# Per-convolution split of the crossed-weight copies: semaphores, SP transfer order, TensorE waits and the early VectorE copies

A Trainium2 kernel in raw Bass, reviewed for correctness before it was run.

## The reference

~~~python
import numpy as np
import jax
import jax.numpy as jnp
def _softmax(x, axis=-1):
    return jax.nn.softmax(x, axis=axis)
def _gelu(x):
    return jax.nn.gelu(x, approximate=True)
def _silu(x):
    return jax.nn.silu(x)
def _sigmoid(x):
    return jax.nn.sigmoid(x)
def _layernorm(x, axis=-1, eps=1e-05):
    m = jnp.mean(x, axis=axis, keepdims=True)
    v = jnp.var(x, axis=axis, keepdims=True)
    return (x - m) / jnp.sqrt(v + eps)
def _scatter_add(tgt, idx, src, axis=0):
    return tgt.at[idx].add(src)
def _segment_sum(src, seg, n):
    return jax.ops.segment_sum(src, seg, n)
kernel_name = 'mk_conv_preact_d1_conv_nchw64_r2_bae7de'
def setup_inputs(seed: int=0):
    np.random.seed(seed)
    _w = jnp.asarray
    def _rec_inputs():
        import jax
        import jax.numpy as jnp
        _gk = jax.random.key(seed)
        x = -9.26e-05 + 0.9999 * jax.random.normal(jax.random.fold_in(_gk, 1), (16, 32, 96, 96), jnp.float32)
        return x
    x = _rec_inputs()
    def _L0_conv_setup():
        import jax, jax.numpy as jnp
        import numpy as np
        NUM_FEAT = 32
        N_EXPERTS = 7
        RES_SCALE = 1.0
        def _conv2d_same(x_nchw, w_oihw, b):
            y = jax.lax.conv_general_dilated(x_nchw, w_oihw, window_strides=(1, 1), padding='SAME', dimension_numbers=('NCHW', 'OIHW', 'NCHW'))
            return y + b[None, :, None, None]
        key = jax.random.key(seed)
        ks = jax.random.split(key, 12)
        B, C, H, W = (16, NUM_FEAT, 96, 96)
        s = 0.05
        inp = {'x': jax.random.normal(ks[0], (B, C, H, W), jnp.float32), 'conv1_w': jax.random.normal(ks[1], (C, C, 3, 3), jnp.float32) * s, 'conv1_b': jax.random.normal(ks[2], (C,), jnp.float32) * s, 'conv2_w': jax.random.normal(ks[3], (C, C, 3, 3), jnp.float32) * s, 'conv2_b': jax.random.normal(ks[4], (C,), jnp.float32) * s, 'experts_w1': jax.random.normal(ks[5], (N_EXPERTS, C, C, 3, 3), jnp.float32) * s, 'experts_b1': jax.random.normal(ks[6], (N_EXPERTS, C), jnp.float32) * s, 'experts_w2': jax.random.normal(ks[7], (N_EXPERTS, C, C, 3, 3), jnp.float32) * s, 'experts_b2': jax.random.normal(ks[8], (N_EXPERTS, C), jnp.float32) * s, 'gate_w': jax.random.normal(ks[9], (N_EXPERTS, C), jnp.float32) * (1.0 / np.sqrt(C)), 'gate_b': jax.random.normal(ks[10], (N_EXPERTS,), jnp.float32) * 0.01}
        return inp
    _L0_conv_all = _L0_conv_setup()
    _L0_conv_in = {k: v for k, v in _L0_conv_all.items() if k in ('conv1_w', 'conv1_b', 'conv2_w', 'conv2_b', 'experts_w1', 'experts_b1', 'experts_w2', 'experts_b2', 'gate_w', 'gate_b')}
    del _L0_conv_all
    return {'x': x, 'L0_conv_conv1_w': _L0_conv_in['conv1_w'], 'L0_conv_conv1_b': _L0_conv_in['conv1_b'], 'L0_conv_conv2_w': _L0_conv_in['conv2_w'], 'L0_conv_conv2_b': _L0_conv_in['conv2_b'], 'L0_conv_experts_w1': _L0_conv_in['experts_w1'], 'L0_conv_experts_b1': _L0_conv_in['experts_b1'], 'L0_conv_experts_w2': _L0_conv_in['experts_w2'], 'L0_conv_experts_b2': _L0_conv_in['experts_b2'], 'L0_conv_gate_w': _L0_conv_in['gate_w'], 'L0_conv_gate_b': _L0_conv_in['gate_b']}
def reference(x, L0_conv_conv1_w, L0_conv_conv1_b, L0_conv_conv2_w, L0_conv_conv2_b, L0_conv_experts_w1, L0_conv_experts_b1, L0_conv_experts_w2, L0_conv_experts_b2, L0_conv_gate_w, L0_conv_gate_b):
    import jax
    import jax.numpy as jnp
    def _L0_conv_ref(x, conv1_w, conv1_b, conv2_w, conv2_b, experts_w1, experts_b1, experts_w2, experts_b2, gate_w, gate_b):
        import jax, jax.numpy as jnp
        import numpy as np
        NUM_FEAT = 32
        N_EXPERTS = 7
        RES_SCALE = 1.0
        def _conv2d_same(x_nchw, w_oihw, b):
            y = jax.lax.conv_general_dilated(x_nchw, w_oihw, window_strides=(1, 1), padding='SAME', dimension_numbers=('NCHW', 'OIHW', 'NCHW'))
            return y + b[None, :, None, None]
        identity = x
        pooled = x.mean(axis=(-2, -1))
        gate = jax.nn.softmax(pooled @ gate_w.T + gate_b)
        kw1 = jnp.einsum('be,eoihw->boihw', gate, experts_w1) + conv1_w
        kb1 = gate @ experts_b1 + conv1_b
        kw2 = jnp.einsum('be,eoihw->boihw', gate, experts_w2) + conv2_w
        kb2 = gate @ experts_b2 + conv2_b
        per_sample = jax.vmap(lambda xi, wi, bi: _conv2d_same(xi[None], wi, bi)[0])
        out1 = jax.nn.relu(per_sample(x, kw1, kb1))
        out2 = per_sample(out1, kw2, kb2)
        return identity + out2 * RES_SCALE
    def _gn(v, G=32, eps=1e-05):
        B_, C_, H_, W_ = v.shape
        g = v.reshape(B_, G, C_ // G, H_, W_)
        m = jnp.mean(g, axis=(2, 3, 4), keepdims=True)
        s = jnp.var(g, axis=(2, 3, 4), keepdims=True)
        return ((g - m) / jnp.sqrt(s + eps)).reshape(v.shape)
    def _ln_c(v, eps=1e-06):
        m = jnp.mean(v, axis=1, keepdims=True)
        s = jnp.var(v, axis=1, keepdims=True)
        return (v - m) / jnp.sqrt(s + eps)
    def _ln_t(v, eps=1e-05):
        m = jnp.mean(v, axis=-1, keepdims=True)
        s = jnp.var(v, axis=-1, keepdims=True)
        return (v - m) / jnp.sqrt(s + eps)
    def _to_tokens(v):
        B_, C_, H_, W_ = v.shape
        return v.reshape(B_, C_, H_ * W_).transpose(0, 2, 1)
    def _from_tokens(t, like):
        B_, C_, H_, W_ = like.shape
        return t.transpose(0, 2, 1).reshape(B_, C_, H_, W_)
    x = x + _L0_conv_ref(_gn(x), L0_conv_conv1_w, L0_conv_conv1_b, L0_conv_conv2_w, L0_conv_conv2_b, L0_conv_experts_w1, L0_conv_experts_b1, L0_conv_experts_w2, L0_conv_experts_b2, L0_conv_gate_w, L0_conv_gate_b)
    return x
_drawn_inputs = setup_inputs
def setup_inputs(seed=0):
    import zlib
    import numpy as np
    out = dict(_drawn_inputs(seed))
    spreads = {}
    factors = {'L0_conv_conv1_b': 3.598,
     'L0_conv_experts_b1': 8.0,
     'L0_conv_experts_b2': 5.905,
     'L0_conv_gate_w': 64.0,
     'L0_conv_gate_b': 36.976}
    for name, (base, spread) in spreads.items():
        noise = np.random.default_rng([zlib.crc32(name.encode()), seed]).standard_normal(out[name].shape)
        drawn = base * np.exp(spread * noise) if base else spread * noise
        out[name] = jnp.asarray(drawn.astype(out[name].dtype))
    for name, factor in factors.items():
        out[name] = (out[name] * factor).astype(out[name].dtype)
    return out
~~~

## The kernel before

This version passed the check below.

~~~python
from contextlib import ExitStack
import concourse.bass as bass
from concourse import mybir
F32 = mybir.dt.float32
F16 = mybir.dt.float16
ALU = mybir.AluOpType
ACT = mybir.ActivationFunctionType
AX_X = mybir.AxisListType.X
P = 128
EPS = 1e-5
WS = 16.0
HS = 0.25
STRAIGHT, CROSSED = 0, 1
HI, LO = 0, 1
PRODUCTS = ((HI, HI), (HI, LO), (LO, HI))
WSETS = 3
RING = 6
LAPS = 2
EARLY = 2
WARM = 7
PARTS = 4
class Sample:
    def __init__(self, i, c):
        self.i, self.c = i, c
    def plus(self, n):
        return Sample(self.i, self.c + n)
    @property
    def number(self):
        return self.i * RING + self.c
    @property
    def parity(self):
        return self.c % 2
    @property
    def ring(self):
        return self.c % RING
    @property
    def lap(self):
        return self.i + self.c // RING
    def known(self, value):
        return isinstance(self.i, int) and self.number == value
    def at_least(self, value):
        if not isinstance(self.i, int):
            assert self.c >= value or self.c + (LAPS - 1) * RING < value
        return self.c >= value
def build(nc, x, w1, b1, w2, b2, ew1, eb1, ew2, eb2, gw, gb, out):
    N, C, H, W = x.shape
    E = ew1.shape[0]
    G = P // C
    NB = H // G
    NS = NB + 1
    RP = W + 2
    GRP = 5
    SPG = NS // GRP
    PIX = NB * W
    TAPS = 3 * 2 * C
    E1 = E + 1
    assert G == 4 and NS == GRP * SPG and SPG * W <= 512 and E1 == 8
    STAT = 6
    SC = PIX // STAT
    LOAD = 16 * G
    STORE = 2 * LOAD
    ctx = ExitStack()
    with ctx:
        def sb(name, shape, dt=F32):
            return ctx.enter_context(nc.sbuf_tensor(name, shape, dt))
        def sem(name):
            return ctx.enter_context(nc.semaphore(name))
        img = [sb(f"img{i}", [P, NB, W]) for i in range(RING)]
        xh = [sb(f"xh{i}", [P, NB, W]) for i in range(2)]
        a1 = [sb(f"a1_{i}", [P, 2, NB, RP], F16) for i in range(2)]
        c1 = [sb(f"c1_{i}", [P, 2, NS, RP], F16) for i in range(2)]
        a2 = [sb(f"a2_{i}", [P, 2, NS, RP], F16) for i in range(2)]
        c2 = [sb(f"c2_{i}", [P, 2, NB, RP], F16) for i in range(2)]
        hid = [sb(f"hid{i}", [P, SPG, W]) for i in range(2)]
        natural = sb("natural", [P, 2, 2, C * 9])
        padded = sb("padded", [P, 2, 2, 3, 5, C])
        bank = sb("bank", [P, E1, 2, TAPS + 1])
        mix = sb("mix", [P, 2, 2, TAPS + 1])
        wts = [[sb(f"wts{i}_{k}", [P, 2, 2, TAPS], F16) for k in range(2)] for i in range(WSETS)]
        small = sb("small", [32, G, C])
        table = sb("table", [P, 3 * E + 2])
        gbias = sb("gbias", [P, E])
        ident = sb("ident", [P, P])
        pick = sb("pick", [P, C])
        same = sb("same", [P, P])
        row = sb("row", [P, G, 2])
        triples = [sb(f"triples{i}", [P, G, 3]) for i in range(2)]
        ones = sb("ones", [P, P])
        free = sb("free", [1, RING])
        minus_half = sb("minus_half", [P, 1])
        bias_scales = sb("bias_scales", [P, 2])
        stats = [sb(f"stats{i}", [P, STAT, 6]) for i in range(RING)]
        mv = [sb(f"mv{i}", [P, 2]) for i in range(RING)]
        col = [sb(f"col{i}", [P, 16]) for i in range(RING)]
        logit = [sb(f"logit{i}", [P, E]) for i in range(RING)]
        expo = [sb(f"expo{i}", [P, E]) for i in range(RING)]
        gwp = [sb(f"gwp{i}", [P, E]) for i in range(RING)]
        gate = [sb(f"gate{i}", [P, E]) for i in range(RING)]
        VEPS, RSTD, NBIAS, RS1, RB, B1, B2, POOLED, NMAX, ESUM, RSUM, MEAN, VAR, SCALED = range(14)
        pg = [ctx.enter_context(nc.psum_tensor(f"pg{i}", [P, 512], F32)) for i in range(GRP)]
        pstat = ctx.enter_context(nc.psum_tensor("pstat", [P, 512], F32))
        pgate = ctx.enter_context(nc.psum_tensor("pgate", [P, 512], F32))
        pset = ctx.enter_context(nc.psum_tensor("pset", [P, 512], F32))
        x_in = [sem(f"x_in{i}") for i in range(RING)]
        crossed1 = [sem(f"crossed1_{i}") for i in range(RING)]
        crossed1_high = [sem(f"crossed1_high{i}") for i in range(EARLY)]
        crossed2 = sem("crossed2")
        stored = [sem(f"stored{i}") for i in range(RING)]
        x_half = [sem(f"x_half{i}") for i in range(EARLY)]
        w_in = [sem(f"w_in{v}") for v in range(2)]
        s_in = sem("s_in")
        ident_ok = sem("ident_ok")
        table_ok = sem("table_ok")
        pads_ok = sem("pads_ok")
        rim_ok = sem("rim_ok")
        small_ok = sem("small_ok")
        table_ps = sem("table_ps")
        padded_ok = [sem(f"padded_ok{v}") for v in range(2)]
        wt_ps = sem("wt_ps")
        wt_act = sem("wt_act")
        wt_dve = sem("wt_dve")
        mv_ok = sem("mv_ok")
        rows_ps = sem("rows_ps")
        veps_ok = sem("veps_ok")
        coef_ok = sem("coef_ok")
        xh_ok = sem("xh_ok")
        hi1_ok = sem("hi1_ok")
        lo1_ok = sem("lo1_ok")
        gwp_ok = sem("gwp_ok")
        gate_ps = sem("gate_ps")
        logit_ok = sem("logit_ok")
        expo_ok = sem("expo_ok")
        bias_ok = sem("bias_ok")
        mix_step = sem("mix_step")
        mix_ok = sem("mix_ok")
        whi_ok = sem("whi_ok")
        w_ok = sem("w_ok")
        w_crossed = [sem(f"w_crossed{i}") for i in range(RING)]
        res_ok = sem("res_ok")
        conv1_ps = sem("conv1_ps")
        hid_ok = sem("hid_ok")
        lo2_ok = sem("lo2_ok")
        conv2_ps = sem("conv2_ps")
        fin_ok = sem("fin_ok")
        dve_link = sem("dve_link")
        pool_link = sem("pool_link")
        class Link:
            def __init__(self, eng, s):
                self.eng, self.sem, self.base, self.n = eng, s, 0, 0
            def __call__(self, ins):
                ins.then_inc(self.sem, 1)
                self.n += 1
                self.eng.wait_ge(self.sem, self.base + self.n)
        def halves(t):
            return t[0:P // 2], t[P // 2:P]
        def g_parity(s, g):
            return (s.c * GRP + g) % 2
        def early(t):
            return isinstance(t.i, int) and t.number < EARLY
        def run(step, s, offset, first, *args):
            t = s.plus(offset)
            if not isinstance(t.i, int):
                assert t.c >= first and t.c + (LAPS - 1) * RING < N
                step(t, *args)
            elif first <= t.number < N:
                step(t, *args)
        def schedule(slot, begin, last):
            for s in range(begin, last + 1):
                slot(Sample(0, s))
        block = ctx.enter_context(nc.Block())
        @block.sync
        def _(sp):
            xv = x.rearrange("n c (k g) w -> n g c k w", g=G)
            ov = out.rearrange("n c (k g) w -> n g c k w", g=G)
            def load(t):
                if early(t):
                    for arrived, b0 in ((x_half[t.ring], 0), (x_in[t.ring], NB // 2)):
                        for g in range(G):
                            sp.dma_start(img[t.ring][g * C:(g + 1) * C, b0:b0 + NB // 2, :],
                                         xv[t.number, g, :, b0:b0 + NB // 2, :]).then_inc(arrived, 16)
                    return
                if not isinstance(t.i, int) or t.at_least(RING):
                    sp.wait_ge(stored[t.ring], STORE * (t.lap + 1))
                for g in range(G):
                    sp.dma_start(img[t.ring][g * C:(g + 1) * C, :, :],
                                 xv[t.number, g]).then_inc(x_in[t.ring], 16)
            def store(t, half):
                if t.known(N - 1):
                    pieces = (((0, 2), (2, 3)), ((3, 4), (4, GRP)))[half]
                else:
                    pieces = (((0, 3),), ((3, GRP),))[half]
                for g0, g1 in pieces:
                    b0, b1 = g0 * SPG, min(g1 * SPG, NB)
                    sp.wait_ge(fin_ok, t.number * GRP + g1)
                    for g in range(G):
                        sp.dma_start(ov[t.number, g, :, b0:b1, :],
                                     img[t.ring][g * C:(g + 1) * C, b0:b1, :]).then_inc(stored[t.ring], 16)
            def cross1(t):
                if early(t):
                    parts = ((hi1_ok, HI, LO, crossed1_high[t.ring]), (lo1_ok, LO, 2, crossed1[t.ring]))
                else:
                    parts = ((lo1_ok, HI, 2, crossed1[t.ring]),)
                for ready, p0, p1, done in parts:
                    sp.wait_ge(ready, t.number + 1)
                    for half, d0 in ((0, 0), (1, 1)):
                        sp.dma_start(halves(c1[t.parity])[half][:, p0:p1, d0:d0 + NB, :].rearrange("p a b w -> p a (b w)"),
                                     halves(a1[t.parity])[half][:, p0:p1].rearrange("p a b w -> p a (b w)")
                                     ).then_inc(done, 16)
            def cross_weights(t):
                sp.wait_ge(w_ok, t.number + 1)
                st, cr = wts[t.c % WSETS][STRAIGHT], wts[t.c % WSETS][CROSSED]
                for a, b in ((0, 1), (1, 0)):
                    sp.dma_start(halves(cr)[a].rearrange("p v a b -> p (v a b)"),
                                 halves(st)[b].rearrange("p v a b -> p (v a b)")).then_inc(w_crossed[t.ring], 16)
            load(Sample(0, 0))
            load(Sample(0, 1))
            load(Sample(0, 2))
            cross1(Sample(0, 0))
            load(Sample(0, 3))
            cross1(Sample(0, 1))
            def slot(s):
                run(load, s, 2, 4)
                run(cross_weights, s, 0, 2)
                run(store, s, -2, 0, 0)
                run(store, s, -2, 0, 1)
                run(cross1, s, 1, 2)
            schedule(slot, 1, 17)
            for b in range(RING):
                images = len(range(b, N, RING)) + (2 if b == (N - 1) % RING else 1)
                sp.wait_ge(stored[b], STORE * images)
        @block.tensor
        def _(pe):
            pe.wait_ge(ident_ok, 1)
            def transpose_table():
                pe.wait_ge(small_ok, 1)
                nc.tensor.transpose(pset[:, 0:32], small[:, :, :].rearrange("p g c -> p (g c)"),
                                    ident[0:32, 0:32]).then_inc(table_ps, 1)
            def transpose_kernels(n):
                v, eg, part = n // 4, n // 2 % 2, n % 2
                if n % 4 == 0:
                    pe.wait_ge(padded_ok[v], 1)
                if n >= 4:
                    pe.wait_ge(wt_act if n % 2 == 0 else wt_dve, (n - 4) // 2 + 1)
                for j in range(3):
                    kw, row = divmod(part * 3 + j, 2)
                    last = nc.tensor.transpose(
                        pg[n % 4][:, j * P:(j + 1) * P],
                        padded[:, v, eg, kw, 1 - row:5 - row, :].rearrange("p h c -> p (h c)"),
                        ident[:, :])
                last.then_inc(wt_ps, 1)
            def warm_up():
                pe.wait_ge(whi_ok, 1)
                for _ in range(WARM):
                    nc.tensor.matmul(pset[:, P:2 * P], ident[:, :], same[:, :], start=True, stop=True)
            def wait_low_part(s):
                pe.wait_ge(lo1_ok, s.number + 1)
                pe.wait_ge(crossed1[s.ring], 32 * (s.lap + 1))
            def gather_rows(t):
                pe.wait_ge(mv_ok, t.number + 1)
                for h0, h1 in ((0, P // 2), (P // 2, P)):
                    last = nc.tensor.matmul(pstat[h0:h1, 0:3 * G], same[:, h0:h1],
                                            triples[t.parity][:, :, :].rearrange("p g a -> p (g a)"),
                                            start=True, stop=True)
                last.then_inc(rows_ps, 1)
            def logits(t):
                pe.wait_ge(gwp_ok, t.number + 1)
                if not t.known(0):
                    pe.wait_ge(logit_ok, t.number)
                for h0, h1 in ((0, P // 2), (P // 2, P)):
                    last = nc.tensor.matmul(pgate[h0:h1, 0:E], ones[:, h0:h1], gwp[t.ring][:, :],
                                            start=True, stop=True)
                last.then_inc(gate_ps, 1)
            def products(v, s, g, pairs, *sides):
                for image, weight in pairs:
                    if early(s) and v == 0 and g == 0 and image == LO:
                        wait_low_part(s)
                    for kw in range(3):
                        for side, (kind, tile, b0, nb, at) in enumerate(sides):
                            last = nc.tensor.matmul(
                                pg[g][side * 64:side * 64 + 64, at:at + nb * W].rearrange("p (b w) -> p b w", w=W),
                                wts[s.c % WSETS][kind][:, v, weight, kw * 64:(kw + 1) * 64],
                                tile[:, image, b0:b0 + nb, kw:kw + W],
                                start=(image, weight, kw) == (HI, HI, 0),
                                stop=(image, weight, kw) == (*PRODUCTS[-1], 2))
                return last
            def conv1_sides(s, g):
                lo = g * SPG
                skip = 1 if g == 0 else 0
                return ((STRAIGHT, a1[s.parity], lo - 1 + skip, SPG - skip, skip * W),
                        (CROSSED, c1[s.parity], lo, SPG, 0))
            def conv1_group(s, g):
                if g == 0:
                    pe.wait_ge(w_crossed[s.ring], 32 * (s.lap + 1))
                    if early(s):
                        pe.wait_ge(crossed1_high[s.ring], 32)
                    else:
                        wait_low_part(s)
                if s.at_least(2):
                    pe.wait_ge(fin_ok, (s.number - 2) * GRP + g + 1)
                else:
                    pe.wait_ge(hid_ok, g + 1)
                products(0, s, g, PRODUCTS, *conv1_sides(s, g)).then_inc(conv1_ps, 1)
            def first_conv1():
                s = Sample(0, 0)
                pe.wait_ge(w_crossed[0], 32)
                pe.wait_ge(crossed1_high[0], 32)
                pe.wait_ge(wt_act, 4)
                pe.wait_ge(wt_dve, 4)
                for g in range(GRP):
                    products(0, s, g, PRODUCTS[:2], *conv1_sides(s, g))
                for g in range(GRP):
                    products(0, s, g, PRODUCTS[2:], *conv1_sides(s, g)).then_inc(conv1_ps, 1)
            def conv2_group(s, g):
                if g == 0:
                    pe.wait_ge(lo2_ok, (s.number + 1) * GRP)
                    pe.wait_ge(crossed2, s.number + 1)
                    pe.wait_ge(rim_ok, s.number + 1)
                if s.at_least(N - 1):
                    pe.wait_ge(fin_ok, (s.number - 1) * GRP + g + 1)
                else:
                    pe.wait_ge(hid_ok, (s.number + 1) * GRP + g + 1)
                n = min(SPG, NB - g * SPG)
                products(1, s, g, PRODUCTS,
                      (CROSSED, c2[s.parity], g * SPG, n, 0),
                      (STRAIGHT, a2[s.parity], g * SPG + 1, n, 0)).then_inc(conv2_ps, 1)
            for n in range(8):
                transpose_kernels(n)
            gather_rows(Sample(0, 0))
            transpose_table()
            logits(Sample(0, 0))
            gather_rows(Sample(0, 1))
            logits(Sample(0, 1))
            warm_up()
            first_conv1()
            conv1_group(Sample(0, 1), 0)
            gather_rows(Sample(0, 2))
            conv1_group(Sample(0, 1), 1)
            conv1_group(Sample(0, 1), 2)
            conv1_group(Sample(0, 1), 3)
            logits(Sample(0, 2))
            def slot(s):
                run(conv1_group, s, 0, 2, 0)
                run(conv1_group, s, 0, 2, 1)
                run(conv1_group, s, 0, 2, 2)
                run(conv1_group, s, 0, 2, 3)
                run(gather_rows, s, 2, 3)
                run(conv1_group, s, 0, 1, 4)
                run(conv2_group, s, -1, 0, 0)
                run(conv2_group, s, -1, 0, 1)
                run(logits, s, 2, 3)
                run(conv2_group, s, -1, 0, 2)
                run(conv2_group, s, -1, 0, 3)
                run(conv2_group, s, -1, 0, 4)
            schedule(slot, 1, 16)
        @block.scalar
        def _(act):
            def load_kernels():
                for v, ew, bw in ((0, ew1, w1), (1, ew2, w2)):
                    kernels = ew.rearrange("e o c h w -> (e o) (c h w)")
                    act.dma_start(natural[:, v, 0, :], kernels[0:P, :]).then_inc(w_in[v], 16)
                    act.dma_start(natural[0:(E - 4) * C, v, 1, :], kernels[P:E * C, :]).then_inc(w_in[v], 16)
                    act.dma_start(natural[(E - 4) * C:P, v, 1, :],
                                  bw.rearrange("o c h w -> o (c h w)")).then_inc(w_in[v], 16)
            def copy_kernels(n):
                v, eg, part = n // 4, n // 2 % 2, n % 2
                act.wait_ge(wt_ps, n + 1)
                nc.scalar.mul(bank[:, 4 * eg:4 * eg + 4, v, part * 96:part * 96 + 96]
                              .rearrange("p e (j o) -> p e j o", j=3),
                              pg[n % 4][:, 0:3 * P].rearrange("p (j e o) -> p e j o", j=3, e=4),
                              WS).then_inc(wt_act, 1)
            def normalise(t):
                c = col[t.ring]
                act.wait_ge(coef_ok, t.number + 1)
                if t.at_least(2):
                    act.wait_ge(lo1_ok, t.number - 1)
                nc.scalar.activation(xh[t.parity][:, :, :], img[t.ring][:, :, :], ACT.Identity,
                                     bias=c[:, NBIAS:NBIAS + 1], scale=c[:, RSTD:RSTD + 1]).then_inc(xh_ok, 1)
            def high_rows(t, b0, b1):
                c = col[t.ring]
                return nc.scalar.activation(a1[t.parity][:, HI, b0:b1, 1:1 + W], img[t.ring][:, b0:b1, :],
                                            ACT.Identity, bias=c[:, NBIAS:NBIAS + 1], scale=c[:, RSTD:RSTD + 1])
            def high_part(t):
                act.wait_ge(coef_ok, t.number + 1)
                if t.at_least(2):
                    act.wait_ge(conv1_ps, (t.number - 1) * GRP)
                else:
                    act.wait_ge(pads_ok, 1)
                high_rows(t, 0, NB).then_inc(hi1_ok, 1)
            def exponentials(t):
                act.wait_ge(logit_ok, t.number + 1)
                c = col[t.ring]
                nc.scalar.activation(expo[t.ring][:, :], logit[t.ring][:, :], ACT.Exp,
                                     bias=c[:, NMAX:NMAX + 1],
                                     accum_out=c[:, ESUM:ESUM + 1]).then_inc(expo_ok, 1)
            def weights_high(t):
                act.wait_ge(mix_ok, t.number + 1)
                if t.at_least(WSETS):
                    act.wait_ge(conv2_ps, (t.number - WSETS + 1) * GRP)
                nc.scalar.copy(wts[t.c % WSETS][STRAIGHT][:, :, HI, :],
                               mix[:, E % 2, :, 0:TAPS]).then_inc(whi_ok, 1)
            def hidden(s, g):
                c = col[s.ring]
                act.wait_ge(conv1_ps, s.number * GRP + g + 1)
                if not (s.known(0) and g < 2):
                    act.wait_ge(lo2_ok, s.number * GRP + g - 1)
                if g == 0 and s.at_least(2):
                    act.wait_ge(conv2_ps, (s.number - 1) * GRP)
                elif g == 0:
                    act.wait_ge(pads_ok, 2)
                j0, j1 = g * SPG, (g + 1) * SPG
                for o in (hid[g_parity(s, g)][:, :, :], a2[s.parity][:, HI, j0:j1, 1:1 + W]):
                    last = nc.scalar.activation(
                        o, pg[g][:, 0:SPG * W].rearrange("p (b w) -> p b w", w=W), ACT.Relu,
                        bias=c[:, B1:B1 + 1], scale=HS / WS)
                last.then_inc(hid_ok, 1)
            def cross2(t, half):
                def copy(p0, p1, b0, b1, first):
                    d, a = (k[t.parity][p0:p1, :, :, :].rearrange("p a b w -> p a (b w)").bitcast(F32) for k in (c2, a2))
                    r = RP // 2
                    return nc.scalar.copy(d[:, :, b0 * r:b1 * r], a[:, :, (b0 + first) * r:(b1 + first) * r])
                if half == 0:
                    act.wait_ge(lo2_ok, (t.number + 1) * GRP)
                    if t.at_least(2):
                        act.wait_ge(conv2_ps, (t.number - 1) * GRP)
                    copy(0, P // 2, 0, NB, 1)
                else:
                    copy(P - C, P, 0, 1, 0)
                    copy(P // 2, P, 1, NB, 0).then_inc(crossed2, 1)
            load_kernels()
            for n in range(0, 8, 2):
                copy_kernels(n)
            act.wait_ge(coef_ok, 1)
            act.wait_ge(pads_ok, 1)
            high_rows(Sample(0, 0), 0, NB // 2)
            exponentials(Sample(0, 0))
            high_rows(Sample(0, 0), NB // 2, NB).then_inc(hi1_ok, 1)
            normalise(Sample(0, 0))
            weights_high(Sample(0, 0))
            exponentials(Sample(0, 1))
            high_part(Sample(0, 1))
            normalise(Sample(0, 1))
            weights_high(Sample(0, 1))
            def slot(s):
                run(hidden, s, 0, 0, 0)
                run(hidden, s, 0, 0, 1)
                run(hidden, s, 0, 0, 2)
                run(hidden, s, 0, 0, 3)
                run(normalise, s, 2, 2)
                run(hidden, s, 0, 0, 4)
                run(weights_high, s, 1, 2)
                run(high_part, s, 2, 2)
                run(cross2, s, 0, 0, 0)
                run(cross2, s, 0, 0, 1)
                run(exponentials, s, 2, 2)
            schedule(slot, 0, 15)
        @block.vector
        def _(dve):
            link = Link(dve, dve_link)
            nc.vector.memset(ones[:, :], 1.0)
            nc.vector.memset(padded[:, :, :, :, 0:5:4, :].rearrange("p v e k h c -> p (v e k) h c"), 0.0)
            def statistics(t):
                if early(t):
                    dve.wait_ge(x_half[t.ring], LOAD)
                else:
                    dve.wait_ge(x_in[t.ring], LOAD * (t.lap + 1))
                flat = img[t.ring][:, :, :].rearrange("p b w -> p (b w)")
                for j in range(STAT):
                    if early(t) and j == STAT // 2:
                        dve.wait_ge(x_in[t.ring], LOAD)
                    last = nc.vector.bn_stats(stats[t.ring][:, j, :], flat[:, j * SC:(j + 1) * SC])
                link(last)
            def aggregate(t):
                link(nc.vector.bn_aggr(mv[t.ring][:, :], stats[t.ring][:, :, :].rearrange("p a b -> p (a b)")))
                pair = mv[t.ring][:, :].rearrange("p (o a) -> p o a", o=1).to_broadcast([P, G, 2])
                nc.vector.tensor_tensor(triples[t.parity][:, :, 1:3], row[:, :, :], pair, ALU.mult).then_inc(mv_ok, 1)
            def channel_moments(t):
                c = col[t.ring]
                dve.wait_ge(rows_ps, t.number + 1)
                link(nc.vector.bn_aggr(c[:, MEAN:VAR + 1], pstat[:, 0:3 * G]))
                nc.vector.tensor_scalar(c[:, VEPS:VEPS + 1], c[:, VAR:VAR + 1], EPS, None,
                                        ALU.add).then_inc(veps_ok, 1)
            def softmax_in(t):
                c = col[t.ring]
                dve.wait_ge(gate_ps, t.number + 1)
                link(nc.vector.scalar_tensor_tensor(out=logit[t.ring][:, :], in0=pgate[:, 0:E],
                                                    scalar=1.0 / G, in1=gbias[:, :],
                                                    op0=ALU.mult, op1=ALU.add))
                nc.vector.tensor_reduce(c[:, NMAX:NMAX + 1], logit[t.ring][:, :], AX_X, ALU.max,
                                        negate=True).then_inc(logit_ok, 1)
            def softmax_out(t):
                c = col[t.ring]
                dve.wait_ge(expo_ok, t.number + 1)
                link(nc.vector.reciprocal(c[:, RSUM:RSUM + 1], c[:, ESUM:ESUM + 1]))
                link(nc.vector.tensor_scalar(gate[t.ring][:, 0:E], expo[t.ring][:, :], c[:, RSUM:RSUM + 1], None,
                                             ALU.mult))
            def mixture(t, e):
                if e == 0 and t.known(0):
                    dve.wait_ge(wt_act, 4)
                    dve.wait_ge(table_ok, 1)
                if e > 0:
                    dve.wait_ge(mix_step, t.number * (E - 1) + e)
                nc.vector.scalar_tensor_tensor(
                    out=mix[:, (e + 1) % 2, :, :], in0=bank[:, e, :, :], scalar=gate[t.ring][:, e:e + 1],
                    in1=bank[:, E, :, :] if e == 0 else mix[:, e % 2, :, :],
                    op0=ALU.mult, op1=ALU.add).then_inc(mix_step if e < E - 1 else mix_ok, 1)
            def biases(t):
                dve.wait_ge(mix_ok, t.number + 1)
                c = col[t.ring]
                nc.vector.tensor_tensor(c[:, B1:B2 + 1], mix[:, E % 2, :, TAPS], bias_scales[:, :],
                                        ALU.mult).then_inc(bias_ok, 1)
            def weights(t):
                dve.wait_ge(whi_ok, t.number + 1)
                st, cr = wts[t.c % WSETS][STRAIGHT], wts[t.c % WSETS][CROSSED]
                nc.vector.tensor_tensor(st[:, :, LO, :], mix[:, E % 2, :, 0:TAPS], st[:, :, HI, :],
                                        ALU.subtract).then_inc(w_ok, 1)
            def cross_early(t):
                dve.wait_ge(w_ok, t.number + 1)
                st, cr = wts[t.c % WSETS][STRAIGHT], wts[t.c % WSETS][CROSSED]
                for a, b in ((0, 1), (1, 0)):
                    last = nc.vector.tensor_copy(halves(cr)[a].rearrange("p v a b -> p (v a b)"),
                                                 halves(st)[b].rearrange("p v a b -> p (v a b)"))
                last.then_inc(w_crossed[t.ring], 32)
            def hidden_low(s, g):
                dve.wait_ge(hid_ok, s.number * GRP + g + 1)
                j0, j1 = g * SPG, (g + 1) * SPG
                nc.vector.tensor_tensor(a2[s.parity][:, LO, j0:j1, 1:1 + W], hid[g_parity(s, g)][:, :, :],
                                        a2[s.parity][:, HI, j0:j1, 1:1 + W], ALU.subtract).then_inc(lo2_ok, 1)
            def clear_rim(s):
                dve.wait_ge(lo2_ok, (s.number + 1) * GRP)
                nc.vector.memset(a2[s.parity][P - C:P, :, NS - 1, 1:1 + W], 0.0).then_inc(rim_ok, 1)
            def finish(s, g):
                dve.wait_ge(conv2_ps, s.number * GRP + g + 1)
                if g == 0:
                    dve.wait_ge(res_ok, s.number + 1)
                b0, b1 = g * SPG, min((g + 1) * SPG, NB)
                r = img[s.ring][:, b0:b1, :]
                nc.vector.scalar_tensor_tensor(
                    out=r, in0=pg[g][:, 0:(b1 - b0) * W].rearrange("p (b w) -> p b w", w=W),
                    scalar=1.0 / (WS * HS), in1=r, op0=ALU.mult, op1=ALU.add).then_inc(fin_ok, 1)
            def repeat_table():
                dve.wait_ge(s_in, 16 * 6)
                link(nc.vector.tensor_copy(small[:, 1, :], small[:, 0, :]))
                nc.vector.tensor_copy(small[:, 2:4, :], small[:, 0:2, :]).then_inc(small_ok, 1)
            def pad_kernels(v):
                dve.wait_ge(w_in[v], 16 * 3)
                for eg in range(2):
                    last = nc.vector.tensor_copy(padded[:, v, eg, :, 1:4, :],
                                             natural[:, v, eg, :].rearrange("p (c h w) -> p w h c", c=C, h=3))
                last.then_inc(padded_ok[v], 1)
            def row_constants():
                dve.wait_ge(ident_ok, 1)
                link(nc.vector.tensor_reduce(pick[:, :], ident[:, :].rearrange("p (g c) -> p c g", g=G), AX_X, ALU.add))
                for g in range(G):
                    nc.vector.tensor_copy(same[:, g * C:(g + 1) * C], pick[:, :])
                link(nc.vector.tensor_reduce(row[:, :, 0], ident[:, :].rearrange("p (g c) -> p g c", g=G), AX_X, ALU.add))
                link(nc.vector.tensor_scalar(row[:, :, 1], row[:, :, 0], float(PIX), None, ALU.mult))
                for i in range(2):
                    last = nc.vector.tensor_copy(triples[i][:, :, 0], row[:, :, 1])
                link(last)
            def copy_table():
                dve.wait_ge(table_ps, 1)
                link(nc.vector.tensor_copy(table[:, :], pset[:, 0:3 * E + 2]))
                nc.vector.tensor_scalar(bank[:, :, :, TAPS:].rearrange("p e v a -> p v (e a)"),
                                        table[:, E:].rearrange("p (v e) -> p v e", v=2), WS, None,
                                        ALU.mult).then_inc(table_ok, 1)
            def copy_kernels(n):
                v, eg, part = n // 4, n // 2 % 2, n % 2
                dve.wait_ge(wt_ps, n + 1)
                ins = nc.vector.tensor_scalar(bank[:, 4 * eg:4 * eg + 4, v, part * 96:part * 96 + 96]
                                              .rearrange("p e (j o) -> p e j o", j=3),
                                              pg[n % 4][:, 0:3 * P].rearrange("p (j e o) -> p e j o", j=3, e=4),
                                              WS, None, ALU.mult)
                ins.then_inc(wt_dve, 1)
                if n == 7:
                    dve.wait_ge(wt_dve, 4)
            row_constants()
            pad_kernels(0)
            copy_kernels(1)
            copy_kernels(3)
            pad_kernels(1)
            copy_kernels(5)
            copy_kernels(7)
            statistics(Sample(0, 0))
            aggregate(Sample(0, 0))
            repeat_table()
            channel_moments(Sample(0, 0))
            copy_table()
            statistics(Sample(0, 1))
            softmax_in(Sample(0, 0))
            aggregate(Sample(0, 1))
            softmax_out(Sample(0, 0))
            mixture(Sample(0, 0), 0)
            mixture(Sample(0, 0), 1)
            channel_moments(Sample(0, 1))
            for e in range(2, E):
                mixture(Sample(0, 0), e)
            biases(Sample(0, 0))
            softmax_in(Sample(0, 1))
            weights(Sample(0, 0))
            cross_early(Sample(0, 0))
            softmax_out(Sample(0, 1))
            for e in range(E):
                mixture(Sample(0, 1), e)
            biases(Sample(0, 1))
            weights(Sample(0, 1))
            cross_early(Sample(0, 1))
            statistics(Sample(0, 2))
            aggregate(Sample(0, 2))
            hidden_low(Sample(0, 0), 0)
            channel_moments(Sample(0, 2))
            hidden_low(Sample(0, 0), 1)
            hidden_low(Sample(0, 0), 2)
            hidden_low(Sample(0, 0), 3)
            hidden_low(Sample(0, 0), 4)
            clear_rim(Sample(0, 0))
            statistics(Sample(0, 3))
            softmax_in(Sample(0, 2))
            def slot(s):
                run(finish, s, -2, 0, 4)
                run(statistics, s, 2, 4)
                run(hidden_low, s, 0, 0, 0)
                run(aggregate, s, 2, 2)
                run(softmax_out, s, 1, 1)
                run(mixture, s, 1, 1, 0)
                run(hidden_low, s, 0, 0, 1)
                run(channel_moments, s, 2, 2)
                run(mixture, s, 1, 1, 1)
                run(mixture, s, 1, 1, 2)
                run(mixture, s, 1, 1, 3)
                run(hidden_low, s, 0, 0, 2)
                run(mixture, s, 1, 1, 4)
                run(mixture, s, 1, 1, 5)
                run(mixture, s, 1, 1, 6)
                run(hidden_low, s, 0, 0, 3)
                run(biases, s, 1, 1)
                run(weights, s, 1, 1)
                run(hidden_low, s, 0, 0, 4)
                run(clear_rim, s, 0, 0)
                run(finish, s, -1, 0, 0)
                run(finish, s, -1, 0, 1)
                run(softmax_in, s, 2, 2)
                run(finish, s, -1, 0, 2)
                run(finish, s, -1, 0, 3)
            schedule(slot, 1, 17)
        @block.gpsimd
        def _(pool):
            link = Link(pool, pool_link)
            nc.gpsimd.memset(minus_half[:, :], -0.5)
            nc.gpsimd.memset(bias_scales[:, 0:1], HS / WS)
            nc.gpsimd.memset(bias_scales[:, 1:2], 1.0 / WS)
            for b in range(RING):
                nc.gpsimd.memset(free[0:1, b:b + 1], 0.0).then_inc(stored[b], STORE)
            link(nc.gpsimd.memset(small[:, :, :], 0.0))
            link(nc.gpsimd.memset(ident[:, :], 0.0))
            nc.gpsimd.affine_select(out=ident[:, :], in_=ident[:, :], compare_op=ALU.not_equal, fill=1.0,
                                    base=0, pattern=[[-1, P]], channel_multiplier=1).then_inc(ident_ok, 1)
            rows = [(gw, 0), (eb1, E), (b1.rearrange("(a c) -> a c", a=1), 2 * E),
                    (eb2, 2 * E + 1), (b2.rearrange("(a c) -> a c", a=1), 3 * E + 1)]
            for src, r in rows:
                nc.gpsimd.dma_start(small[r:r + src.shape[0], 0, :], src).then_inc(s_in, 16)
            nc.gpsimd.dma_start(gbias[:, :], gb.rearrange("(a e) -> a e", a=1).to_broadcast([P, E])).then_inc(s_in, 16)
            pool.wait_ge(ident_ok, 1)
            for i in range(2):
                link(nc.gpsimd.memset(c2[i][P // 2:P - C, :, 0, :], 0.0))
            for straight, shifted in ((a1, c1), (a2, a2)):
                for i in range(2):
                    link(nc.gpsimd.memset(straight[i][:, :, :, 0:RP:RP - 1], 0.0))
                    last = nc.gpsimd.memset(shifted[i][:, :, 0:NS:NS - 1, :], 0.0)
                last.then_inc(pads_ok, 1)
            def coefficients(t):
                c = col[t.ring]
                pool.wait_ge(veps_ok, t.number + 1)
                link(nc.gpsimd.tensor_tensor(c[:, RSTD:RSTD + 1], c[:, VEPS:VEPS + 1], minus_half[:, :], ALU.pow))
                nc.gpsimd.tensor_scalar(c[:, NBIAS:NBIAS + 1], c[:, MEAN:MEAN + 1], c[:, RSTD:RSTD + 1], -1.0,
                                        ALU.mult, ALU.mult).then_inc(coef_ok, 1)
                nc.gpsimd.tensor_scalar(c[:, RS1:RS1 + 1], c[:, RSTD:RSTD + 1], 1.0, None, ALU.add)
                link(nc.gpsimd.tensor_tensor(c[:, SCALED:SCALED + 1], mv[t.ring][:, 0:1], c[:, RSTD:RSTD + 1],
                                             ALU.mult))
                link(nc.gpsimd.tensor_tensor(c[:, POOLED:POOLED + 1], c[:, SCALED:SCALED + 1],
                                             c[:, NBIAS:NBIAS + 1], ALU.add))
                if t.known(0):
                    pool.wait_ge(table_ok, 1)
                nc.gpsimd.tensor_tensor(gwp[t.ring][:, :], table[:, 0:E],
                                        c[:, POOLED:POOLED + 1].to_broadcast([P, E]), ALU.mult).then_inc(gwp_ok, 1)
            def low_part(t, q0, q1):
                for q in range(q0, q1):
                    b0, b1 = q * NB // PARTS, (q + 1) * NB // PARTS
                    if q == 0:
                        pool.wait_ge(hi1_ok, t.number + 1)
                        pool.wait_ge(xh_ok, t.number + 1)
                    last = nc.gpsimd.tensor_tensor(a1[t.parity][:, LO, b0:b1, 1:1 + W], xh[t.parity][:, b0:b1, :],
                                                   a1[t.parity][:, HI, b0:b1, 1:1 + W], ALU.subtract)
                if q1 == PARTS:
                    last.then_inc(lo1_ok, 1)
            def residual_bias(t):
                c = col[t.ring]
                pool.wait_ge(bias_ok, t.number + 1)
                link(nc.gpsimd.tensor_tensor(c[:, RB:RB + 1], c[:, B2:B2 + 1], c[:, NBIAS:NBIAS + 1], ALU.add))
            def residual(t):
                c = col[t.ring]
                for b0, b1 in ((0, NB // 2), (NB // 2, NB)):
                    last = nc.gpsimd.tensor_scalar(img[t.ring][:, b0:b1, :], img[t.ring][:, b0:b1, :],
                                                   c[:, RS1:RS1 + 1], c[:, RB:RB + 1], ALU.mult, ALU.add)
                last.then_inc(res_ok, 1)
            coefficients(Sample(0, 0))
            coefficients(Sample(0, 1))
            low_part(Sample(0, 0), 0, PARTS)
            low_part(Sample(0, 1), 0, PARTS)
            def slot(s):
                run(residual_bias, s, 0, 0)
                run(low_part, s, 1, 2, 0, PARTS)
                run(coefficients, s, 2, 2)
                run(residual, s, 0, 0)
            schedule(slot, 0, 15)
_INS = ["x"] + [f"L0_conv_{n}" for n in ("conv1_w", "conv1_b", "conv2_w", "conv2_b", "experts_w1", "experts_b1",
                                         "experts_w2", "experts_b2", "gate_w", "gate_b")]
def kernel(**inputs):
    import numpy as _np
    import concourse.bacc as _bacc
    from concourse import mybir as _mybir
    from concourse.bass_utils import run_bass_kernel_spmd as _run
    nc = _bacc.Bacc("TRN2", target_bir_lowering=False, num_devices=1)
    arrays, args = {}, []
    for name in _INS:
        a = _np.ascontiguousarray(inputs[name])
        arrays[f"in_{name}"] = a
        args.append(nc.dram_tensor(f"in_{name}", a.shape, _mybir.dt.from_np(a.dtype), kind="ExternalInput").ap())
    shape = arrays["in_x"].shape
    args.append(nc.dram_tensor("out_0", shape, _mybir.dt.from_np(arrays["in_x"].dtype), kind="ExternalOutput").ap())
    build(nc, *args)
    r = _run(nc, [arrays], core_ids=[0])
    return r.results[0]["out_0"]
~~~

## The change

Each sample's mixed weights are copied with the two partition halves swapped, and one semaphore used to gate both convolutions on the whole copy. The change splits the copy and its semaphore by convolution, so that conv1 waits only for its own half of the bytes. The conv2 part is issued by SP after the stores of an older image, and conv2 waits for it just before its first group. The two early samples, which VectorE copies itself, are split in the same way.

~~~diff
--- before.py
+++ after.py
@@ -134,9 +134,9 @@
         mix_step = sem("mix_step")
         mix_ok = sem("mix_ok")
         whi_ok = sem("whi_ok")
         w_ok = sem("w_ok")
-        w_crossed = [sem(f"w_crossed{i}") for i in range(RING)]
+        w_crossed = [[sem(f"w_crossed{i}_{v}") for v in range(2)] for i in range(RING)]
         res_ok = sem("res_ok")
         conv1_ps = sem("conv1_ps")
         hid_ok = sem("hid_ok")
         lo2_ok = sem("lo2_ok")
@@ -205,25 +205,26 @@
                     for half, d0 in ((0, 0), (1, 1)):
                         sp.dma_start(halves(c1[t.parity])[half][:, p0:p1, d0:d0 + NB, :].rearrange("p a b w -> p a (b w)"),
                                      halves(a1[t.parity])[half][:, p0:p1].rearrange("p a b w -> p a (b w)")
                                      ).then_inc(done, 16)
-            def cross_weights(t):
+            def cross_weights(t, v):
                 sp.wait_ge(w_ok, t.number + 1)
                 st, cr = wts[t.c % WSETS][STRAIGHT], wts[t.c % WSETS][CROSSED]
                 for a, b in ((0, 1), (1, 0)):
-                    sp.dma_start(halves(cr)[a].rearrange("p v a b -> p (v a b)"),
-                                 halves(st)[b].rearrange("p v a b -> p (v a b)")).then_inc(w_crossed[t.ring], 16)
+                    sp.dma_start(halves(cr)[a][:, v].rearrange("p a b -> p (a b)"),
+                                 halves(st)[b][:, v].rearrange("p a b -> p (a b)")).then_inc(w_crossed[t.ring][v], 16)
             load(Sample(0, 0))
             load(Sample(0, 1))
             load(Sample(0, 2))
             cross1(Sample(0, 0))
             load(Sample(0, 3))
             cross1(Sample(0, 1))
             def slot(s):
                 run(load, s, 2, 4)
-                run(cross_weights, s, 0, 2)
+                run(cross_weights, s, 0, 2, 0)
                 run(store, s, -2, 0, 0)
                 run(store, s, -2, 0, 1)
+                run(cross_weights, s, 0, 2, 1)
                 run(cross1, s, 1, 2)
             schedule(slot, 1, 17)
             for b in range(RING):
                 images = len(range(b, N, RING)) + (2 if b == (N - 1) % RING else 1)
@@ -289,9 +290,9 @@
                 return ((STRAIGHT, a1[s.parity], lo - 1 + skip, SPG - skip, skip * W),
                         (CROSSED, c1[s.parity], lo, SPG, 0))
             def conv1_group(s, g):
                 if g == 0:
-                    pe.wait_ge(w_crossed[s.ring], 32 * (s.lap + 1))
+                    pe.wait_ge(w_crossed[s.ring][0], 32 * (s.lap + 1))
                     if early(s):
                         pe.wait_ge(crossed1_high[s.ring], 32)
                     else:
                         wait_low_part(s)
@@ -301,9 +302,9 @@
                     pe.wait_ge(hid_ok, g + 1)
                 products(0, s, g, PRODUCTS, *conv1_sides(s, g)).then_inc(conv1_ps, 1)
             def first_conv1():
                 s = Sample(0, 0)
-                pe.wait_ge(w_crossed[0], 32)
+                pe.wait_ge(w_crossed[0][0], 32)
                 pe.wait_ge(crossed1_high[0], 32)
                 pe.wait_ge(wt_act, 4)
                 pe.wait_ge(wt_dve, 4)
                 for g in range(GRP):
@@ -314,8 +315,9 @@
                 if g == 0:
                     pe.wait_ge(lo2_ok, (s.number + 1) * GRP)
                     pe.wait_ge(crossed2, s.number + 1)
                     pe.wait_ge(rim_ok, s.number + 1)
+                    pe.wait_ge(w_crossed[s.ring][1], 32 * (s.lap + 1))
                 if s.at_least(N - 1):
                     pe.wait_ge(fin_ok, (s.number - 1) * GRP + g + 1)
                 else:
                     pe.wait_ge(hid_ok, (s.number + 1) * GRP + g + 1)
@@ -515,12 +517,13 @@
                                         ALU.subtract).then_inc(w_ok, 1)
             def cross_early(t):
                 dve.wait_ge(w_ok, t.number + 1)
                 st, cr = wts[t.c % WSETS][STRAIGHT], wts[t.c % WSETS][CROSSED]
-                for a, b in ((0, 1), (1, 0)):
-                    last = nc.vector.tensor_copy(halves(cr)[a].rearrange("p v a b -> p (v a b)"),
-                                                 halves(st)[b].rearrange("p v a b -> p (v a b)"))
-                last.then_inc(w_crossed[t.ring], 32)
+                for v in range(2):
+                    for a, b in ((0, 1), (1, 0)):
+                        last = nc.vector.tensor_copy(halves(cr)[a][:, v].rearrange("p a b -> p (a b)"),
+                                                     halves(st)[b][:, v].rearrange("p a b -> p (a b)"))
+                    last.then_inc(w_crossed[t.ring][v], 32)
             def hidden_low(s, g):
                 dve.wait_ge(hid_ok, s.number * GRP + g + 1)
                 j0, j1 = g * SPG, (g + 1) * SPG
                 nc.vector.tensor_tensor(a2[s.parity][:, LO, j0:j1, 1:1 + W], hid[g_parity(s, g)][:, :, :],
~~~

## The check

The check is the build for the chip, then a run in the instruction-level simulator with its race detector on. The run must end, and the outputs must be finite and agree with the reference within bounds. The ways it can end:

A. it passes
B. a data race: two accesses to the same memory (SBUF, PSUM or DRAM) that nothing orders, a PSUM bank conflict among them
C. a semaphore race: a wait that different increments can meet, or an increment or clear that is not ordered with a wait and can change what the wait sees
D. deadlock or hang: instructions wait on each other for ever, whether the build finds the cycle, the simulator stops, or the run times out
E. NaN or inf turns up in an output or on the way
F. wrong values: finite, but they differ from the reference by more than the check allows
G. a read of memory that was never written or still holds another tile's data, or an access out of bounds
H. the build refuses the kernel: no space, an operand or instruction that the hardware rules do not allow, or a check of the builder such as low-precision accumulation
I. the chip stops the program with an error

## The review, before the run

**Names and shapes.** `w_crossed` is now `[RING][2]`. Its users are `cross_weights`, `cross_early`, `conv1_group`, `first_conv1` and `conv2_group`, and each of them indexes both levels. `halves(cr)[a][:, v]` is [64, 2, 192], and the merge `"p a b -> p (a b)"` is contiguous at 384 fp16 elements. v=1 starts 768 bytes into the row, which is aligned. Source and destination shapes match. Semaphores rise by six to about 73 named ones, under the 256 on the core, of which some are reserved.

**Counts.** For samples 0 and 1, `last.then_inc(w_crossed[t.ring][v], 32)` fires once per v, after both half copies on an in-order engine. From sample 2 on, two DMAs of 16 each go to `[t.ring][v]`. The waits are `32 * (s.lap + 1)`: ring 0 sees 32, 64, 96 for samples 0, 6, 12. Both `run(cross_weights, s, 0, 2, v)` calls start at sample 2, so nothing is counted twice.

**Could a later increment satisfy an older wait?** Sample t+6's DMAs need `w_ok` at t+7. That follows `weights_high(t+6)`, which waits for conv2 of t+3 through `conv2_ps`. PE has passed conv2(t), and its wait on `[ring][1]`, long before. Safe.

**CROSSED set reuse (three sets).** The v=1 DMA of sample t overwrites what conv2(t-3) read. The chain is `conv2_ps >= (t-2)*5` on ACT, then `whi_ok`, `w_ok`, and SP's `sp.wait_ge(w_ok, t.number + 1)`. Safe.

**STRAIGHT set reuse.** This is the place that deserves the least trust, because conv1 no longer proves that the v=1 DMA has finished reading STRAIGHT. The next writer is `weights_high(t+3)`, which waits for all five groups of conv2(t). conv2(t) group 0 now has `pe.wait_ge(w_crossed[s.ring][1], 32 * (s.lap + 1))`, so the DMA read is finished before ACT writes. VectorE's LO write waits on `whi_ok` after that. Closed.

**New overlap.** conv1(t) may read CROSSED v=0 while the DMA fills v=1. Per partition these are bytes 0–767 and 768–1535, which are disjoint. `products(0, ...)` and `products(1, ...)` pick the matching v. STRAIGHT for both v is ready for PE because the v=0 DMA was issued after `w_ok`.

**Deadlock.** `cross_weights(s, 1)` waits on `w_ok` at s+1, already met by the v=0 call, so SP gains no new blocking condition. It does now sit behind `store(s-2)`, which needs `finish(s-2, 4)`, the first VectorE step of slot s. That step needs conv2(s-2) from PE slot s-1. The consumer conv2(s) is in PE slot s+1, behind conv1(s+1), which already needs `cross1(s+1)`, issued later on SP. So no new cycle arises.

First case: s=2 waits for `store(0)`, hence conv2(0) in PE slot 1, which uses the early VectorE copy. Last case: s=15 waits for `store(13)`, hence conv2(13) in slot 14, and conv2(15) runs in slot 16. Both are clear.

**Early samples.** `cross_early` waits for `w_ok` before reading STRAIGHT LO. conv2(0) and conv2(1) wait for 32 on their own semaphores. The four copies keep the same partition starts as the two they replace.

**End of run.** The last v=1 DMAs are awaited by conv2(15), and the final `stored` waits are unchanged.

**DMA limits.** SP issues two more transfers per slot. Each has one 768-byte run per partition, so descriptor counts are tiny.

**Numerics and uninitialised reads.** The bytes and arithmetic are unchanged. Every CROSSED byte of both v is written before its gated read.

Chances: A 95%, B 1.5%, C 1%, D 1%, E 0.2%, F 0.5%, G 0.3%, H 0.4%, I 0.1%.

Forecast: A

## The result

The version passed the check. It also gave the right result on a Trainium2 chip.

## Why

Both the simulator check and a Trainium2 chip gave the right result. No run is shown with any of the lines below left out, so the "slips" are reasoned from the code and were not run.

**Reuse of the STRAIGHT weights.** Before the change, conv1's wait for the whole copy also showed that the copy had finished reading `wts[...][STRAIGHT]`. Of the two parts of the copy, conv1 now waits only for the one counted in `w_crossed[s.ring][0]`, so the v=1 transfer may still be reading STRAIGHT while conv1 runs.

The next writer is `weights_high(t+3)`. ACT holds it with `act.wait_ge(conv2_ps, (t.number - WSETS + 1) * GRP)`, which for t+3 means all five groups of conv2(t). Group 0 of conv2(t) comes after `pe.wait_ge(w_crossed[s.ring][1], 32 * (s.lap + 1))`. That one new line therefore orders two things: conv2's read of CROSSED, and the reuse of STRAIGHT three samples later.

Without it both would lose the wait for the v=1 copy's own count; for samples 0 and 1 the copies also stand before `hidden_low` on VectorE, whose `lo2_ok` conv2 awaits. The Trainium skill, on its page "DMA: Bandwidth & Descriptors", states that transfers on one queue are not ordered with each other and that only the full semaphore count shows the data has landed.

**Reuse of the CROSSED weights.** The v=1 transfer of sample t writes bytes that conv2(t-3) read. SP issues it behind `sp.wait_ge(w_ok, t.number + 1)`. That increment follows `whi_ok`, which follows ACT's wait for conv2(t-3).

**Separate semaphores.** Each of the twelve semaphores receives 32 for each sample of its ring slot: two transfers of 16, or one VectorE increment of 32 for samples 0 and 1. Ring 0 reaches 32, 64 and 96 for samples 0, 6 and 12, and `32 * (s.lap + 1)` matches.

The transfers of t+6 cannot disturb the wait for t. They need `weights_high(t+6)`, hence conv2(t+3), which PE issues after both waits for t. Had v=0 and v=1 shared one semaphore with targets 32 and 64, early completions of v=1 could have filled conv1's count while v=0 was still landing.

**The early samples.** In `cross_early` the line `last.then_inc(w_crossed[t.ring][v], 32)` stands inside the loop over v. One indent to the left, only index 1 would have been raised. `first_conv1` would then wait for ever at `pe.wait_ge(w_crossed[0][0], 32)`.

**The place in SP's program.** In SP slot s the v=1 call stands after `run(store, s, -2, 0, 1)`. That store waits for `fin_ok` of sample s-2, hence for conv2(s-2) in PE slot s-1. The waiter for the v=1 copy is conv2(s), in PE slot s+1, two slots after conv2(s-2).

The wait on `w_ok` inside the v=1 call was already met by the v=0 call, so SP blocks nowhere new. For samples 2 to 14, PE must pass conv1(s+1) before conv2(s). conv1(s+1) already needs `cross1(s+1)`, which SP issues after the v=1 copy, so the new PE wait closes no cycle. Sample 15 has no conv1(16). There the count decides: `store(13)` needs conv2(13) in slot 14, and conv2(15) runs in slot 16. Had the copy been placed behind the store of sample s itself, PE and SP would have waited on each other.

**Data split.** `[:, v]` cuts each partition row into bytes 0–767 and 768–1535. conv1 reads only v=0 and conv2 only v=1, through `[:, v, weight, ...]`. A transfer of v=1 beside conv1 therefore touches none of conv1's bytes.

**Not settled.** No timing is shown, so nothing says whether conv1 starts sooner. The pass covers the whole program and does not test each wait alone.

## On a chip

A simulator pass does not fix the order in which real transfers land: the skill page on DMA says completion is not first-in-first-out per issuing engine, so a transfer's place in the queue does not show that it has landed, and a wait for its full count does. The code waits for 32 per sample on a semaphore of its own for each convolution, and the chip run gave the right result. How often the v=1 copy was still in flight during conv1 on the chip is not shown.

## The review in hindsight

The forecast was right. The step that decided it was the one under "STRAIGHT set reuse": "conv1 no longer proves that the v=1 DMA has finished reading STRAIGHT". It looked past the visible consumer of the copy to the next writer of the copy's source. It then closed the gap with the line in `conv2_group` and ACT's wait on `conv2_ps`.

The deadlock paragraph also did the needed work. It placed `store(s-2)`, conv2(s-2) and conv2(s) in their slots, and showed that PE already waits for something SP issues later. That argument does not reach sample 15, which has no following conv1. The review covered it separately with "conv2(15) runs in slot 16".

The counts were worked with real numbers, and the total of 73 semaphores agrees with the declarations. No step in the review turned out to be wrong.

## What to carry to other kernels

When one wait is split or moved later, list everything the old wait proved, including that a transfer had finished reading its source, and find a line that still proves each item. Give each part of a split transfer its own semaphore when consumers wait for the parts separately, because completions of two transfers in flight can fill one count together. When a transfer is moved behind other waits in a queue, trace the instructions that feed those waits back across the engines and check that none of them stands behind the transfer's consumer, for the first and last trips too.
